# Start-up of the attention phase: order of the first weight loads and projection units, and the lag between score windows and value matmuls in the opening iterations

A Trainium2 kernel in raw Bass for eight cores, reviewed for correctness before it was run.

## The reference

~~~python
import numpy as np
import jax
import jax.numpy as jnp
def _softmax(x, axis=-1):
    return jax.nn.softmax(x, axis=axis)
def _gelu(x):
    return jax.nn.gelu(x, approximate=True)
def _silu(x):
    return jax.nn.silu(x)
def _sigmoid(x):
    return jax.nn.sigmoid(x)
def _layernorm(x, axis=-1, eps=1e-5):
    m = jnp.mean(x, axis=axis, keepdims=True)
    v = jnp.var(x, axis=axis, keepdims=True)
    return (x - m) / jnp.sqrt(v + eps)
def _scatter_add(tgt, idx, src, axis=0):
    return tgt.at[idx].add(src)
def _segment_sum(src, seg, n):
    return jax.ops.segment_sum(src, seg, n)
kernel_name = 'mk_seq_postln_d1_jaxref_1024_1cb6d5'
def setup_inputs(seed: int = 0):
    np.random.seed(seed)
    _w = jnp.asarray
    def _L0_attn_setup():
        import jax, jax.numpy as jnp
        import numpy as np
        NUM_HEADS = 16
        key = jax.random.key(seed)
        kx, kq, kk, kv = jax.random.split(key, 4)
        N, S, D = (2, 4096, 1024)
        scale = 1.0 / np.sqrt(D)
        x = jax.random.normal(kx, (N, S, D), dtype=jnp.float32)
        Wq = jax.random.normal(kq, (D, D), dtype=jnp.float32) * scale
        Wk = jax.random.normal(kk, (D, D), dtype=jnp.float32) * scale
        Wv = jax.random.normal(kv, (D, D), dtype=jnp.float32) * scale
        return {'x': x, 'Wq': Wq, 'Wk': Wk, 'Wv': Wv}
    _L0_attn_in = _L0_attn_setup()
    def _L0_ffn_setup():
        import jax, jax.numpy as jnp
        import numpy as np
        HIDDEN = 1024
        NUM_EXPERTS = 16
        TOP_K = 6
        EPS = 1e-10
        key = jax.random.key(seed)
        k1, k2, k3, k4 = jax.random.split(key, 4)
        tokens = jax.random.normal(k1, (4, 2048, HIDDEN), dtype=jnp.float32)
        bound = 1.0 / np.sqrt(HIDDEN)
        router_w = jax.random.uniform(k2, (NUM_EXPERTS, HIDDEN), jnp.float32, -bound, bound)
        router_b = jax.random.uniform(k3, (NUM_EXPERTS,), jnp.float32, -bound, bound)
        expert_w = jax.random.normal(k4, (NUM_EXPERTS, HIDDEN, HIDDEN), dtype=jnp.float32) / np.sqrt(HIDDEN)
        return {'tokens': tokens, 'router_w': router_w, 'router_b': router_b, 'expert_w': expert_w}
    _L0_ffn_in = _L0_ffn_setup()
    _d = {
        "L0_attn_x": _L0_attn_in["x"],
        "L0_attn_Wq": _L0_attn_in["Wq"],
        "L0_attn_Wk": _L0_attn_in["Wk"],
        "L0_attn_Wv": _L0_attn_in["Wv"],
        "L0_ffn_router_w": _L0_ffn_in["router_w"],
        "L0_ffn_router_b": _L0_ffn_in["router_b"],
        "L0_ffn_expert_w": _L0_ffn_in["expert_w"],
    }
    _x0 = _d["L0_attn_x"]
    _d["L0_attn_x"] = jax.random.normal(jax.random.fold_in(jax.random.key(seed), 1), (4, 4096, 1024), dtype=_x0.dtype)
    del _x0
    return _d
def reference(L0_attn_x, L0_attn_Wq, L0_attn_Wk, L0_attn_Wv, L0_ffn_router_w, L0_ffn_router_b, L0_ffn_expert_w):
    def _L0_attn_ref(x, Wq, Wk, Wv):
        import jax, jax.numpy as jnp
        import numpy as np
        NUM_HEADS = 16
        N, S, D = x.shape
        H = NUM_HEADS
        hd = D // H
        q = (x @ Wq.T).reshape(N, S, H, hd).transpose(0, 2, 1, 3)
        k = (x @ Wk.T).reshape(N, S, H, hd).transpose(0, 2, 1, 3)
        v = (x @ Wv.T).reshape(N, S, H, hd).transpose(0, 2, 1, 3)
        energy = jnp.einsum('nhqd,nhkd->nhqk', q, k)
        attn = jax.nn.softmax(energy / jnp.sqrt(jnp.float32(hd)), axis=3)
        out = jnp.einsum('nhql,nhld->nhqd', attn, v)
        return out.transpose(0, 2, 1, 3).reshape(N, S, D)
    def _L0_ffn_ref(tokens, router_w, router_b, expert_w):
        import jax, jax.numpy as jnp
        import numpy as np
        HIDDEN = 1024
        NUM_EXPERTS = 16
        TOP_K = 6
        EPS = 1e-10
        B, S, H = tokens.shape
        E = expert_w.shape[0]
        T = B * S
        logits = jnp.einsum('bsh,eh->bse', tokens, router_w) + router_b
        probs = jax.nn.softmax(logits, axis=-1)
        top_p, top_i = jax.lax.top_k(probs, TOP_K)
        top_p = top_p / (jnp.sum(top_p, axis=-1, keepdims=True) + EPS)
        x = tokens.reshape(T, H)
        flat_i = top_i.reshape(T, TOP_K)
        flat_p = top_p.reshape(T, TOP_K)
        gate = jnp.zeros((T, E), dtype=flat_p.dtype)
        gate = gate.at[jnp.arange(T)[:, None], flat_i].add(flat_p)
        acc = jnp.maximum(jnp.sum(gate, axis=-1), EPS)
        out = jnp.zeros_like(x)
        for e in range(E):
            out = out + x @ expert_w[e] * gate[:, e:e + 1]
        out = (out / acc[:, None]).reshape(B, S, H)
        out = out + EPS * jnp.sum(top_p, axis=-1, keepdims=True)
        return out
    x = L0_attn_x
    x = _layernorm(x + _L0_attn_ref(x, L0_attn_Wq, L0_attn_Wk, L0_attn_Wv), axis=-1)
    x = _layernorm(x + _L0_ffn_ref(x, L0_ffn_router_w, L0_ffn_router_b, L0_ffn_expert_w), axis=-1)
    return x
~~~

## The kernel before

This version passed the check below.

Parts that the change does not touch are left out, as marked.

~~~python
import numpy as np
import ml_dtypes
import concourse.bass as bass
import concourse.mybir as mybir
from concourse.bass_utils import run_bass_kernel_spmd
dt = mybir.dt
AF = mybir.ActivationFunctionType
ALU = mybir.AluOpType
AX = mybir.AxisListType
BF16 = ml_dtypes.bfloat16
D = 1024
SQ = 4096
TOK = 2048
NE = 16
CH = 8
NPAIR = 8
NSEC = SQ // 512
NKC = SQ // 128
NQB = TOK // 256
NT = TOK // 128
WPB = NKC // 2
LEAD = 3
WARM = 42
NWIN = NPAIR * NQB * WPB
EPS_LN = 1e-5
EPS_MOE = 1e-10
ABSENT = 256.0
SLOTS = 64
NPE = NE // 2
NU = NPE * NT
VW = 66
RING = 6
class Line:
    def __init__(self, sem):
        self.sem = sem
        self.n = 0
        self.fns = []
        self.passed = {}
    def do(self, fn):
        self.fns.append(fn)
    def tick(self, fn):
        self.n += 1
        self.fns.append(lambda e: fn(e).then_inc(self.sem, 1))
        return (self.sem, self.n)
    def wait(self, token):
        if token is None:
            return
        sem, v = token
        if self.passed.get(id(sem), 0) >= v:
            return
        self.passed[id(sem)] = v
        self.fns.append(lambda e: e.wait_ge(sem, v))
def build():
    nc = bass.Bass("TRN2", target_bir_lowering=False)
    d_xs = nc.dram_tensor("xs", [NSEC, 128, 4096], dt.float32, kind="ExternalInput").ap()
    d_xtm = nc.dram_tensor("xtm", [TOK, D], dt.float32, kind="ExternalInput").ap()
    d_wp = nc.dram_tensor("wp", [NPAIR, 128, 3072], dt.float32, kind="ExternalInput").ap()
    d_rw = nc.dram_tensor("rw", [128, CH * NE], dt.float32, kind="ExternalInput").ap()
    d_rb = nc.dram_tensor("rb", [128, 2 * NE], dt.float32, kind="ExternalInput").ap()
    d_ew = nc.dram_tensor("ew", [NE, 128, CH * D], dt.float32, kind="ExternalInput").ap()
    d_cb = nc.dram_tensor("cb", [128, 384], dt.bfloat16, kind="ExternalInput").ap()
    d_ci = nc.dram_tensor("ci", [128, 144], dt.float32, kind="ExternalInput").ap()
    d_y = nc.dram_tensor("y", [TOK, D], dt.float32, kind="ExternalOutput").ap()
    cms = []
    def alloc(name, shape, dtype, psum=False):
        cm = nc.psum_tensor(name, shape, dtype) if psum else nc.sbuf_tensor(name, shape, dtype)
        cms.append(cm)
        return cm.__enter__()
    def mksem(name):
        cm = nc.semaphore(name)
        cms.append(cm)
        return cm.__enter__()
    CB = alloc("s_CB", [128, 384], dt.bfloat16)
    CI = alloc("s_CI", [128, 144], dt.float32)
    idb, before, ones = CB[:, 0:128], CB[:, 128:256], CB[:, 256:384]
    rwb = alloc("s_rwb", [128, CH * NE], dt.bfloat16)
    rb2 = alloc("s_rb2", [128, 2 * NE], dt.float32)
    XT = alloc("s_XT", [128, NSEC * 4096], dt.bfloat16)
    ACC = alloc("s_ACC", [128, NT * D], dt.float32)
    KV = alloc("s_KV", [128, 2 * (SQ + NKC * 2 * VW + TOK)], dt.bfloat16)
    WP = alloc("s_WP", [128, 2 * 3072], dt.bfloat16)
    PR = alloc("s_PR", [128, RING * 1024], dt.bfloat16)
    X1B = alloc("s_X1B", [128, 2 * D], dt.bfloat16)
    OB = alloc("s_OB", [128, 264], dt.float32)
    TMP = alloc("s_TMP", [128, 256], dt.float32)
    RZ = alloc("s_RZ", [128, 4], dt.float32)
    GT = alloc("s_GT", [128, NT * NE], dt.float32)
    RK = alloc("s_RK", [128, NT * NE], dt.float32)
    CNT = alloc("s_CNT", [1, NT * NE], dt.float32)
    G3 = alloc("s_G3", [128, NT * NE * 3], dt.bfloat16)
    SB = alloc("s_SB", [128, 2 * NE], dt.bfloat16)
    GR = alloc("s_GR", [128, 2 * NE], dt.float32)
    GS = alloc("s_GS", [128, 4], dt.float32)
    OGS = alloc("s_OGS", [128, 1], dt.float32)
    FLG = alloc("s_FLG", [1, 2 * NPE], dt.int32)
    EP2 = alloc("s_EP2", [128, NT], dt.float32)
    ST = alloc("s_ST", [128, 12], dt.float32)
    MV = alloc("s_MV", [128, NT * 2], dt.float32)
    LV = alloc("s_LV", [128, NT], dt.float32)
    RS = alloc("s_RS", [128, NT], dt.float32)
    LG = alloc("s_LG", [128, 32], dt.float32)
    EX = alloc("s_EX", [128, 64], dt.float32)
    SL = alloc("s_SL", [128, 32], dt.float32)
    M8 = alloc("s_M8", [128, 16], dt.float32)
    SM = alloc("s_SM", [128, 20], dt.float32)
    PS = alloc("s_PS", [128, 4096], dt.float32, psum=True)
    def bank(i, w=512):
        return PS[:, i * 512: i * 512 + w]
    def kt_buf(c):
        return KV[:, (c % 2) * SQ: (c % 2 + 1) * SQ]
    VOFF = 2 * SQ
    VSZ = NKC * 2 * VW
    def v_buf(c):
        return KV[:, VOFF + (c % 2) * VSZ: VOFF + (c % 2 + 1) * VSZ]
    QOFF = VOFF + 2 * VSZ
    def q_buf(c):
        return KV[:, QOFF + (c % 2) * TOK: QOFF + (c % 2 + 1) * TOK]
    def w_buf(c, m):
        o = (c % 2) * 3072 + m * 1024
        return WP[:, o: o + 1024]
    def xsec(s):
        return XT[:, s * 4096: (s + 1) * 4096]
    def acc(t, lo=0, hi=D):
        return ACC[:, t * D + lo: t * D + hi]
    EWB = [XT[:, 16384:24576], XT[:, 24576:32768], KV[:, 0:8192], KV[:, 8192:16384]]
    gC = mksem("gC")
    gK = mksem("gK")
    gQ = mksem("gQ")
    gX = [mksem(f"gX{s}") for s in range(NSEC)]
    gW = [mksem("gW0"), mksem("gW1")]
    gE = [mksem(f"gE{i}") for i in range(4)]
    yA = [mksem(f"yA{i}") for i in range(NQB)]
    yO = mksem("yO")
    T = Line(mksem("tS"))
    V = Line(mksem("vS"))
    S = Line(mksem("sS"))
    G = Line(mksem("pS"))
    Y = Line(mksem("yS"))
    def load(line, dst, src, sem):
        line.do(lambda e: e.dma_start(out=dst, in_=src).then_inc(sem, 16))
    def vdrain():
        V.do(lambda v: v.drain())
    w_tok = {}
    x_tok = {}
    def load_w(c, gate=None):
        G.wait(gate)
        load(G, WP[:, (c % 2) * 3072: (c % 2 + 1) * 3072], d_wp[c], gW[c % 2])
        for m in range(3):
            w_tok[(c, m)] = (gW[c % 2], 16 * (c // 2 + 1))
    load(G, WP[:, 0:1024], d_wp[0][:, 0:1024], gK)
    w_tok[(0, 0)] = (gK, 16)
    for s in range(NSEC):
        load(G, xsec(s), d_xs[s], gX[s])
        x_tok[s] = (gX[s], 16)
        if s == 0:
            load(G, WP[:, 1024:2048], d_wp[0][:, 1024:2048], gQ)
            w_tok[(0, 1)] = (gQ, 16)
            load(G, WP[:, 2048:3072], d_wp[0][:, 2048:3072], gW[0])
            w_tok[(0, 2)] = (gW[0], 16)
    load_w(1)
    load(G, rwb[:, :], d_rw, gC)
    load(G, CB[:, :], d_cb, gC)
    load(G, CI[:, :], d_ci, gC)
    load(G, rb2[:, :], d_rb, gC)
    const_tok = (gC, 64)
    x0_tok = {}
    Y.wait(x_tok[NSEC - 2])
    for t in range(NT):
        load(Y, acc(t), d_xtm[t * 128:(t + 1) * 128, :], yA[t // 2])
        x0_tok[t // 2] = (yA[t // 2], 32)
    T.wait(V.tick(lambda v: v.memset(PR[:, 0:512], 0.0)))
    for _ in range(WARM):
        T.do(lambda t: t.matmul(PS[:, 0:512], PR[:, 0:128], PR[:, 0:512], start=True, stop=True))
    V.do(lambda v: v.memset(KV[:, VOFF:VOFF + 2 * VSZ], 1.0))
    vdrain()
    free = {b: [] for b in range(8)}
    fill_banks = [[7, 2, 3]]
    fu = [0]
    k_tok, q_tok, v_tok = {}, {}, {}
    unfinished = [False]
    def claim(b):
        for tok in free[b]:
            T.wait(tok)
    def fill_bank():
        b = fill_banks[0][fu[0] % len(fill_banks[0])]
        fu[0] += 1
        claim(b)
        return b
    def unit_kq(c, s, m):
        b = fill_bank()
        T.wait(w_tok[(c, m)])
        T.wait(x_tok[s])
        for dc in range(CH):
            def mm(t, dc=dc):
                return t.matmul(bank(b), w_buf(c, m)[:, dc * 128:(dc + 1) * 128],
                                xsec(s)[:, dc * 512:(dc + 1) * 512],
                                start=(dc == 0), stop=(dc == CH - 1))
            unfinished[0] = dc < CH - 1
            if dc < CH - 1:
                T.do(mm)
            else:
                done = T.tick(mm)
            if dc < CH - 1:
                yield 1
        V.wait(done)
        dst = (kt_buf(c) if m == 0 else q_buf(c))[:, s * 512:(s + 1) * 512]
        tok = V.tick(lambda v: v.tensor_copy(dst, bank(b)))
        free[b] = [tok]
        (k_tok if m == 0 else q_tok)[(c, s)] = tok
        yield 1
    def unit_v(c, s):
        b = fill_bank()
        T.wait(w_tok[(c, 2)])
        T.wait(x_tok[s])
        for tt in range(4):
            for dc in range(CH):
                def mm(t, dc=dc, tt=tt):
                    return t.matmul(
                        PS[:, b * 512 + tt * 128: b * 512 + (tt + 1) * 128],
                        xsec(s)[:, dc * 512 + tt * 128: dc * 512 + (tt + 1) * 128],
                        w_buf(c, 2)[:, dc * 128:(dc + 1) * 128],
                        start=(dc == 0), stop=(dc == CH - 1))
                if (tt, dc) != (3, CH - 1):
                    T.do(mm)
                else:
                    done = T.tick(mm)
                unfinished[0] = (tt, dc) != (3, CH - 1)
                if dc % 4 == 3 and unfinished[0]:
                    yield 1
        V.wait(done)
        dst = v_buf(c).rearrange("p (k h w) -> p k h w", h=2, w=VW)[:, s * 4:(s + 1) * 4, :, 0:64]
        src = bank(b).rearrange("p (k h w) -> p k h w", h=2, w=64)
        tok = V.tick(lambda v: v.tensor_copy(dst, src))
        free[b] = [tok]
        v_tok[(c, s)] = tok
        yield 1
    def run(unit):
        for _ in unit:
            pass
    act = {}
    pending = []
    def fill(steps):
        while steps > 0:
            if not pending:
                break
            if next(pending[0], None) is None:
                pending.pop(0)
                continue
            steps -= 1
            if not unfinished[0]:
                break
    def next_up(units):
        i = 1 if unfinished[0] else 0
        pending[i:i] = units
    def settle():
        while unfinished[0]:
            next(pending[0])
    def need(table, key):
        while key not in table:
            if next(pending[0], None) is None:
                pending.pop(0)
        return table[key]
    order = [(0, qb, 4 * s + 2 * k) for s in range(NSEC) for qb in range(LEAD) for k in range(2)]
    order += [(c, qb, 2 * w) for c in range(NPAIR) for qb in range(NQB) for w in range(WPB)
              if c > 0 or qb >= LEAD]
    NLEAD = LEAD * WPB
    EARLY = NLEAD - 8
    def slot_of(n):
        return n % 2 if n < NLEAD + 2 else (n - NLEAD - 2) % 3
    def acc_bank(c, qb):
        return (6, 4, 5)[qb] if c == 0 and qb < LEAD else 6
    def scores(n):
        c, qb, kc = order[n]
        i = slot_of(n)
        claim(2 * i)
        claim(2 * i + 1)
        T.wait(need(k_tok, (c, kc // 4)))
        T.wait(need(q_tok, (c, qb // 2)))
        for k in range(2):
            for h in range(2):
                def mm(t, h=h, k=k):
                    rows = slice(h * 64, (h + 1) * 64)
                    o = (2 * i + h) * 512 + k * 256
                    return t.matmul(PS[:, o:o + 256],
                                    kt_buf(c)[rows, (kc + k) * 128:(kc + k + 1) * 128],
                                    q_buf(c)[rows, qb * 256:(qb + 1) * 256],
                                    start=True, stop=True, tile_position=(h * 64, 0))
                if (k, h) == (1, 1):
                    done = T.tick(mm)
                else:
                    T.do(mm)
        S.wait(done)
        act[n] = S.tick(lambda s: s.activation(
            PR[:, (n % RING) * 1024:(n % RING + 1) * 1024],
            PS[:, i * 1024:(i + 1) * 1024], AF.Exp, bias=-3.0, scale=0.125))
        free[2 * i] = free[2 * i + 1] = [act[n]]
    def values(n):
        c, qb, kc = order[n]
        T.wait(act[n])
        T.wait(need(v_tok, (c, kc // 4)))
        ab = acc_bank(c, qb)
        if kc == 0:
            claim(ab)
        for k in range(2):
            for h in range(2):
                for q in range(2):
                    def mm(t, h=h, q=q, k=k):
                        o = ab * 512 + (h * 2 + q) * VW
                        p = (n % RING) * 1024 + h * 512 + k * 256 + q * 128
                        v0 = ((kc + k) * 2 + h) * VW
                        return t.matmul(PS[:, o:o + 65], PR[:, p:p + 128],
                                        v_buf(c)[:, v0:v0 + 65],
                                        start=(kc + k == 0 and h == 0 and q == 0),
                                        stop=(kc + k == NKC - 1), skip_group_check=True)
                    if kc + k == NKC - 1 and h == 1 and q == 1:
                        epilogue(c, qb, T.tick(mm))
                    else:
                        T.do(mm)
    epi_tok = {}
    def epilogue(c, qb, done):
        ob = OB[:, :]
        vdrain()
        V.wait(done)
        ab = acc_bank(c, qb)
        tok = V.tick(lambda v: v.tensor_copy(
            ob.rearrange("p (g w) -> p g w", w=VW)[:, :, 0:65],
            bank(ab, 264).rearrange("p (g w) -> p g w", w=VW)[:, :, 0:65]))
        free[ab] = [tok]
        epi_tok[(c, qb)] = tok
        V.wait(x0_tok[qb])
        o = ob.rearrange("p (h q w) -> p h q w", h=2, w=VW)
        rz = RZ[:, :].rearrange("p (h q) -> p h q", h=2)
        tmp = TMP[:, :].rearrange("p (h q w) -> p h q w", h=2, w=64)
        a = ACC[:, qb * 2 * D:(qb + 1) * 2 * D].rearrange("p (q w) -> p q w", q=2)
        vdrain()
        V.do(lambda v: v.reciprocal(rz, o[:, :, :, 64]))
        vdrain()
        for h in range(2):
            V.do(lambda v, h=h: v.tensor_tensor(
                tmp[:, h], o[:, h, :, 0:64],
                rz[:, h].unsqueeze(2).to_broadcast([128, 2, 64]), ALU.mult))
        vdrain()
        for h in range(2):
            lo = (2 * c + h) * 64
            V.do(lambda v, h=h, lo=lo: v.tensor_tensor(
                a[:, :, lo:lo + 64], tmp[:, h], a[:, :, lo:lo + 64], ALU.add))
    xa_tok, x1_tok, x1t_tok, gate_tok, mv_tok, rs_tok = {}, {}, {}, {}, {}, {}
    def mv(t, k):
        return MV[:, t * 2 + k: t * 2 + k + 1]
    def stats(t):
        vdrain()
        for k in range(2):
            V.do(lambda v, k=k: v.bn_stats(ST[:, k * 6:(k + 1) * 6], acc(t, k * 512, (k + 1) * 512)))
        vdrain()
        mv_tok[t] = V.tick(lambda v: v.bn_aggr(MV[:, t * 2: t * 2 + 2], ST[:, :]))
    def rstd(t, n):
        S.wait(mv_tok[t + n - 1])
        var = MV[:, t * 2:(t + n) * 2].rearrange("p (i k) -> p i k", k=2)[:, :, 1]
# ... lines 359 to 377 left out
    def turn1(t, half):
# ... lines 379 to 381 left out
        for cc in range(4):
# ... lines 383 to 386 left out
            if cc < 3:
                T.do(mm)
            else:
                done = T.tick(mm)
        unfinished[0] = False
# ... lines 392 to 402 left out
    def logits(qb):
        b = fill_bank()
        T.wait(x1t_tok[qb * 2 + 1])
        for i in range(2):
            t = qb * 2 + i
            for dc in range(CH):
# ... lines 409 to 413 left out
                if (i, dc) != (1, CH - 1):
                    T.do(mm)
                else:
                    done = T.tick(mm)
        V.wait(done)
        V.wait(const_tok)
        V.wait(ex_tok[qb - 1] if qb else None)
        free[b] = [V.tick(lambda v: v.tensor_tensor(LG[:, :], bank(b, 2 * NE), rb2[:, :], ALU.add))]
        l3 = LG[:, :].rearrange("p (i e) -> p i e", i=2)
# ... lines 423 to 435 left out
    def router_exp(qb):
        S.wait(lg_tok[qb])
        S.wait(gate_tok[qb - 2] if qb > 1 else None)
        ex_tok[qb] = S.tick(lambda s: s.activation(ex(qb), LG[:, :], AF.Exp, bias=0.0, scale=1.0))
    def gating(qb):
# ... lines 441 to 457 left out
        yield
        V.wait(gate_tok[qb - 1] if qb else None)
        G.wait(rank_tok[qb - 1] if qb else None)
        V.do(lambda v: v.reduce_sum(sm(3), m3[:, :, 0:6], axis=AX.X))
        top = V.tick(lambda v: v.tensor_tensor(s3, e3, m3[:, :, 5:6].to_broadcast([128, 2, NE]),
# ... lines 463 to 532 left out
    OXS, OPUT, OPT = WP[:, 3072:4096], WP[:, 4480:4608], PR[:, 4608:4736]
# ... lines 534 to 624 left out
    def run_expert(u):
# ... lines 626 to 629 left out
        for jh in range(2):
# ... lines 631 to 633 left out
            done = e_end[u] = all_mms(expert_mms(p, jh, b, xs(u)))
            if jh == 0 and pending:
                run(pending.pop(0))
            S.wait(done)
            S.wait(gs_tok[u])
            S.wait(sc_tok.get((u - 2, 1)))
            hi_tok[(u, jh)] = S.tick(lambda s, h=h, b=b: s.activation(
                hi(u)[:, h], bank(b), AF.Copy, bias=0.0, scale=GS[:, u % 4:u % 4 + 1]))
            V.wait(hi_tok[(u, jh)])
            V.wait(sc_tok.get((u - 2, 1)))
            lo_tok[(u, jh)] = V.tick(lambda v, h=h, b=b: v.scalar_tensor_tensor(
                lo(u)[:, h], bank(b), GS[:, u % 4:u % 4 + 1], hi(u)[:, h], ALU.mult, ALU.subtract))
            free[b] = [lo_tok[(u, jh)]]
    def put_back(u):
        p, t = seq[u]
        T.wait(pt_tok[u])
        for jh in range(2):
            T.wait(lo_tok[(u, jh)])
            claim(OB2[jh])
            sc_tok[(u, jh)] = all_mms(back_mms(jh, pts(u), hi(u), lo(u)))
            V.wait(sc_tok[(u, jh)])
            V.wait(xa_tok[t])
            a = acc(t, jh * 512, (jh + 1) * 512)
            if p == 0:
                tok = V.tick(lambda v, a=a, jh=jh: v.scalar_tensor_tensor(
                    a, bank(OB2[jh]), EP2[:, t:t + 1], a, ALU.add, ALU.add))
            else:
                tok = V.tick(lambda v, a=a, jh=jh: v.tensor_tensor(a, bank(OB2[jh]), a, ALU.add))
            free[OB2[jh]] = [tok]
    flag_tok = []
    def flags():
        cnt = CNT[:, :].rearrange("o (t p i) -> o p t i", t=NT, i=2)
        def row(ap):
            return ap.rearrange("o (p t) -> o p t", t=NT)
        mx, over, bits = TMP[0:1, 0:NU], OB[0:1, 0:NU], OB[0:1, NU:2 * NU]
        V.do(lambda v: v.tensor_reduce(row(mx), cnt, axis=AX.X, op=ALU.max))
        vdrain()
        V.do(lambda v: v.tensor_scalar(over, mx, SLOTS + 0.5, None, ALU.is_gt))
        vdrain()
        V.do(lambda v: v.reduce_sum(EX[0:1, 0:NPE], row(over), axis=AX.X))
        V.do(lambda v: v.tensor_tensor(
            row(bits), row(over), CI[0:1, 128:128 + NT].unsqueeze(1).to_broadcast([1, NPE, NT]),
            ALU.mult))
        vdrain()
        V.do(lambda v: v.reduce_sum(EX[0:1, NPE:2 * NPE], row(bits), axis=AX.X))
        vdrain()
        flag_tok.append(V.tick(lambda v: v.tensor_copy(FLG[:, :], EX[0:1, 0:2 * NPE])))
    oT, oV, oS, oG, oC, oE, oP, oA = (
        mksem(n) for n in ("oT", "oV", "oS", "oG", "oC", "oE", "oP", "oA"))
    V.do(lambda v: v.sem_inc(oP, 1))
    V.do(lambda v: v.sem_inc(oA, 1))
    many_reg, tile_reg = {}, {}
    def spill(p, u):
        h0, l0 = hi(u + 1), lo(u + 1)
        def newest(tokens):
            latest = {}
            for sem, v in tokens:
                latest[id(sem)] = (sem, max(v, latest.get(id(sem), (sem, 0))[1]))
            return list(latest.values())
        to_gather = newest(tok for b in (GB, GB + 1, MB) for tok in free[b])
        to_run = newest([tok for b in YB + OB2 for tok in free[b]]
                        + [e_tok[2 * p], e_tok[2 * p + 1]])
        back = sc_tok[(u - 1, 1)]
        for line in (T, V, S, G):
            line.wait(flag_tok[0])
        def many(e):
            if id(e) not in many_reg:
                many_reg[id(e)] = e.alloc_register(f"many{len(many_reg)}")
            e.reg_load(many_reg[id(e)], FLG[0:1, p:p + 1])
            return many_reg[id(e)]
        def tiles(e, work):
            if id(e) not in tile_reg:
                k = len(tile_reg)
                tile_reg[id(e)] = (e.alloc_register(f"tiles{k}"), e.alloc_register(f"tile{k}"))
            word, part = tile_reg[id(e)]
            e.reg_load(word, FLG[0:1, NPE + p:NPE + p + 1])
            def among(t0, t1):
                e.reg_alu(part, word, (1 << t1) - (1 << t0), ALU.bitwise_and)
                with e.If_ne(part, 0):
                    if t1 - t0 == 1:
                        work(e, t0)
                    else:
                        among(t0, (t0 + t1) // 2)
                        among((t0 + t1) // 2, t1)
            among(0, NT // 2)
            among(NT // 2, NT)
        def gpsimd(e):
            n = many(e)
            with e.If_ne(n, 0):
                tiles(e, take_tile)
        def take_tile(e, t):
            e.tensor_copy(OX, x1b(t))
            e.tensor_copy(OG3, G3[:, (t * NE + 2 * p) * 3:(t * NE + 2 * p + 2) * 3])
            for i in range(2):
                col = t * NE + 2 * p + i
                ins = e.tensor_scalar(OPUT[:, i * SLOTS:(i + 1) * SLOTS], CI[:, SLOTS:2 * SLOTS],
                                      RK[:, col:col + 1], None, ALU.is_equal)
            ins.then_inc(oG, 1)
            e.wait_ge(oC, 1)
            e.sem_clear(oC)
        def tensor(e):
            n = many(e)
            with e.If_ne(n, 0):
                for sem, v in to_gather:
                    e.wait_ge(sem, v)
                with e.Fori(0, n):
                    e.wait_ge(oP, 1)
                    e.sem_clear(oP)
                    e.wait_ge(oG, 1)
                    e.sem_clear(oG)
                    for mm in gather_mms(OX, OPUT) + turn_mms(OG3, OPUT):
                        ins = mm(e)
                    ins.then_inc(oT, 1)
                    for sem, v in to_run:
                        e.wait_ge(sem, v)
                    e.wait_ge(oS, 1)
                    e.sem_inc(oC, 1)
                    for jh in range(2):
                        for mm in expert_mms(p, jh, YB[jh], OXS):
                            ins = mm(e)
                        ins.then_inc(oT, 1)
                    for jh in range(2):
                        e.wait_ge(oV, 2 + jh)
                        for mm in back_mms(jh, OPT, h0, l0):
                            ins = mm(e)
                        ins.then_inc(oT, 1)
                    e.sem_inc(oE, 1)
        def vector(e):
            n = many(e)
            with e.If_ne(n, 0):
                tiles(e, one_tile)
        def one_tile(e, t):
            e.wait_ge(oS, 1)
            e.reduce_sum(OGS[:, :], PS[:, MB * 512 + 128: MB * 512 + 131],
                         axis=AX.X).then_inc(oV, 1)
            for jh in range(2):
                e.wait_ge(oS, 2 + jh)
                h = slice(jh * 512, (jh + 1) * 512)
                e.scalar_tensor_tensor(l0[:, h], bank(YB[jh]), OGS[:, :], h0[:, h],
                                       ALU.mult, ALU.subtract).then_inc(oV, 1)
            for jh in range(2):
                e.wait_ge(oT, 4 + jh)
                a = acc(t, jh * 512, (jh + 1) * 512)
                e.tensor_tensor(a, bank(OB2[jh]), a, ALU.add)
            e.drain()
            e.wait_ge(oE, 2)
            for sem in (oT, oV, oS, oE):
                e.sem_clear(sem)
            e.sem_inc(oP, 1)
            e.sem_inc(oA, 1)
        def scalar(e):
            n = many(e)
            with e.If_ne(n, 0):
                e.wait_ge(*back)
                with e.Fori(0, n):
                    e.activation(LG[0:1, 0:1], EX[0:1, 0:1], AF.Copy, bias=0.0, scale=1.0)
                    e.wait_ge(oA, 1)
                    e.sem_clear(oA)
                    e.wait_ge(oT, 1)
                    e.activation(OXS, PS[:, GB * 512: GB * 512 + 1024], AF.Copy, bias=0.0, scale=1.0)
                    e.activation(OPT, bank(MB, 128), AF.Copy, bias=0.0, scale=1.0).then_inc(oS, 1)
                    e.wait_ge(oV, 1)
                    for jh in range(2):
                        e.wait_ge(oT, 2 + jh)
                        h = slice(jh * 512, (jh + 1) * 512)
                        e.activation(h0[:, h], bank(YB[jh]), AF.Copy, bias=0.0,
                                     scale=OGS[:, :]).then_inc(oS, 1)
                    e.sem_inc(oE, 1)
        G.do(gpsimd)
        T.do(tensor)
        V.do(vector)
        S.do(scalar)
        added = V.tick(lambda v: v.drain())
        for b in OB2:
            free[b] = free[b] + [added]
    def normal2(t):
        line = G if t < NT - 2 else V
        line.wait(rs_tok[t])
        Y.wait(line.tick(lambda e: e.tensor_scalar(acc(t), acc(t), mv(t, 0), RS[:, t:t + 1],
                                                   ALU.subtract, ALU.mult)))
        load(Y, d_y[t * 128:(t + 1) * 128, :], acc(t), yO)
    NQS = NQB // 2
    AHEAD = (1, 2, 2, 3, 3, 4, 4)
    def proj_units(c):
        own = range(AHEAD[c - 1], NQS) if c else ()
        return ([unit_kq(c, s, 1) for s in own]
                + [u for s in range(NSEC) for u in (unit_kq(c + 1, s, 0), unit_v(c + 1, s))]
                + [unit_kq(c + 1, s, 1) for s in range(AHEAD[c])])
    per_pair = NQB * WPB
    last0 = (NPAIR - 1) * per_pair
    for qb in range(NQB):
        base = (last0 + (qb + 1) * WPB) // 2 + 2
        for i in range(2):
            t = qb * 2 + i
            at(base + i, lambda t=t: stats(t))
            at(base + 4 + i, lambda t=t: normal1(t))
        at(base + 3, lambda qb=qb: rstd(qb * 2, 2))
        for off, i, half in ((5, 0, 0), (6, 0, 1), (9, 1, 0), (10, 1, 1)):
            at(base + off, lambda t=qb * 2 + i, half=half: pending.append(turn1(t, half)))
        at(base + 11, lambda qb=qb: pending.append(logits(qb)))
    pending.extend([unit_kq(0, 0, 0), unit_kq(0, 0, 1), unit_v(0, 0), unit_kq(0, 1, 0),
                    unit_v(0, 1), unit_kq(0, 1, 1)])
    pending.extend(u for s in range(2, NSEC) for u in (unit_kq(0, s, 0), unit_v(0, s)))
    pending.extend(unit_kq(0, s, 1) for s in range(2, NQB // 2))
    for _ in range(3):
        run(pending.pop(0))
    fill_banks[0] = [7]
    todo = []
    for m in range(NWIN // 2):
        step[0] = m
        n = 2 * m
        c = n // per_pair
        r = n % per_pair
        if n == EARLY:
            pending.extend(proj_units(0))
        if r == 4 and 0 < c < NPAIR - 1:
            pending.extend(proj_units(c))
        for k in range(2):
            scores(n + k)
            todo.append(n + k)
        ended = False
        while todo and todo[0] <= n - 2:
            c_, qb_, kc_ = order[todo[0]]
            if ended and kc_ == 0:
                break
            ended = kc_ == NKC - 2
            values(todo.pop(0))
        fill(8 if n < EARLY else 4 if c == 0 and m % 5 < 2 else 3)
        if m == NWIN // 2 - 4:
            for u in range(3):
                place(u)
        for fn in later.pop(m, []):
            fn()
        if r == per_pair // 2 and c + 2 < NPAIR:
            assert (c, NSEC - 1) in v_tok and (c, NQS - 1) in q_tok
            load_w(c + 2, (T.sem, T.n))
        if n == last0 - 2:
            while pending:
                run(pending.pop(0))
            load_e(0, [(T.sem, T.n)])
            load_e(1)
    gather(0)
    while todo:
        values(todo.pop(0))
    att_end = (T.sem, T.n)
    load_e(2, [att_end])
    load_e(3)
    settle()
    gather(1)
    at_end = {p: max(u for u in range(NU) if seq[u][0] == p) for p in range(NPE)}
    for u in range(NU):
        p, t = seq[u]
        run_expert(u)
        if u + 2 < NU:
            gather(u + 2)
        if u + 3 < NU:
            place(u + 3)
        if p == NPE - 1 and t > 1:
            stats(t - 2)
        if u > 0:
            put_back(u - 1)
        if p == NPE - 1 and t > 2:
            rstd(t - 3, 1)
            normal2(t - 3)
        for k in range(2):
            step[0] = NWIN // 2 + 2 * u + k
            for fn in later.pop(step[0], []):
                fn()
        if u == at_end[p] and p < NPE - 1:
            spill(p, u)
            if p == NPE - 2:
                spill(p + 1, u)
        for q in range(NPE - 2):
            if u == at_end[q] + 1:
                for i in range(2):
                    load_e(2 * q + 4 + i, [e_end[u]])
    put_back(NU - 1)
    for t in (NT - 3, NT - 2, NT - 1):
        if t > NT - 3:
            stats(t)
        rstd(t, 1)
        normal2(t)
    Y.wait((yO, 16 * NT))
    G.wait((yO, 16 * NT))
    with nc.Block() as block:
        @block.sync
        def _(e):
            for fn in Y.fns:
                fn(e)
        @block.gpsimd
        def _(e):
            for fn in G.fns:
                fn(e)
        @block.tensor
        def _(e):
            for fn in T.fns:
                fn(e)
        @block.vector
        def _(e):
            for fn in V.fns:
                fn(e)
        @block.scalar
        def _(e):
            for fn in S.fns:
                fn(e)
    for cm in cms[::-1]:
        cm.__exit__(None, None, None)
    return nc
_NC = None
def kernel(L0_attn_x, L0_attn_Wq, L0_attn_Wk, L0_attn_Wv,
           L0_ffn_router_w, L0_ffn_router_b, L0_ffn_expert_w):
    global _NC
    x = np.ascontiguousarray(np.asarray(L0_attn_x, dtype=np.float32))
    def by_pair(w):
        wt = np.asarray(w, np.float32).T.reshape(CH, 128, NPAIR, 128)
        return wt.transpose(2, 1, 0, 3)
    wp = np.ascontiguousarray(np.stack(
        [by_pair(L0_attn_Wk), by_pair(L0_attn_Wq), by_pair(L0_attn_Wv)], axis=2
    ).reshape(NPAIR, 128, 3072))
    rw = np.ascontiguousarray(np.asarray(L0_ffn_router_w, np.float32).T.reshape(
        CH, 128, NE).transpose(1, 0, 2).reshape(128, CH * NE))
    rb = np.ascontiguousarray(np.broadcast_to(
        np.tile(np.asarray(L0_ffn_router_b, np.float32), 2), (128, 2 * NE)))
    ew = np.ascontiguousarray(np.asarray(L0_ffn_expert_w, np.float32).reshape(
        NE, CH, 128, D).transpose(0, 2, 1, 3).reshape(NE, 128, CH * D))
    cb = np.concatenate([np.eye(128), np.triu(np.ones((128, 128)), 1), np.ones((128, 128))],
                        axis=1).astype(BF16)
    ci = np.ascontiguousarray(np.broadcast_to(np.concatenate(
        [np.arange(128) - ABSENT, 2.0 ** np.arange(NT)]).astype(np.float32), (128, 144)))
    in_maps = []
    for core in range(8):
        n, h = core // 2, core % 2
        own = x[n, h * TOK:(h + 1) * TOK]
        other = x[n, (1 - h) * TOK:(2 - h) * TOK]
        xa = np.concatenate([own, other], axis=0).reshape(NSEC, 512, CH, 128)
        in_maps.append({
            "xs": np.ascontiguousarray(xa.transpose(0, 3, 2, 1).reshape(NSEC, 128, 4096)),
            "xtm": np.ascontiguousarray(own),
            "wp": wp, "rw": rw, "rb": rb, "ew": ew, "cb": cb, "ci": ci,
        })
    if _NC is None:
        _NC = build()
    res = run_bass_kernel_spmd(_NC, in_maps, core_ids=list(range(8)))
    out = np.concatenate([r["y"] for r in res.results], axis=0)
    return out.reshape(4, SQ, D)
~~~

## The change

The change shortens the time before the first score matmuls and exponentials. The V slice of the first pair's weights is loaded after the second section of x, so that section arrives earlier. Only the first K and Q units run before the window loop; the second Q unit moves up and the first V unit moves into the loop. Value matmuls trail the scores by a longer lag in the opening windows, so TensorE can issue six windows of scores before it needs V.

~~~diff
--- before.py
+++ after.py
@@ -154,8 +154,9 @@
         x_tok[s] = (gX[s], 16)
         if s == 0:
             load(G, WP[:, 1024:2048], d_wp[0][:, 1024:2048], gQ)
             w_tok[(0, 1)] = (gQ, 16)
+        if s == 1:
             load(G, WP[:, 2048:3072], d_wp[0][:, 2048:3072], gW[0])
             w_tok[(0, 2)] = (gW[0], 16)
     load_w(1)
     load(G, rwb[:, :], d_rw, gC)
@@ -830,13 +831,13 @@
         at(base + 3, lambda qb=qb: rstd(qb * 2, 2))
         for off, i, half in ((5, 0, 0), (6, 0, 1), (9, 1, 0), (10, 1, 1)):
             at(base + off, lambda t=qb * 2 + i, half=half: pending.append(turn1(t, half)))
         at(base + 11, lambda qb=qb: pending.append(logits(qb)))
-    pending.extend([unit_kq(0, 0, 0), unit_kq(0, 0, 1), unit_v(0, 0), unit_kq(0, 1, 0),
-                    unit_v(0, 1), unit_kq(0, 1, 1)])
+    pending.extend([unit_kq(0, 0, 0), unit_kq(0, 0, 1), unit_kq(0, 1, 1), unit_v(0, 0),
+                    unit_kq(0, 1, 0), unit_v(0, 1)])
     pending.extend(u for s in range(2, NSEC) for u in (unit_kq(0, s, 0), unit_v(0, s)))
     pending.extend(unit_kq(0, s, 1) for s in range(2, NQB // 2))
-    for _ in range(3):
+    for _ in range(2):
         run(pending.pop(0))
     fill_banks[0] = [7]
     todo = []
     for m in range(NWIN // 2):
@@ -851,15 +852,15 @@
         for k in range(2):
             scores(n + k)
             todo.append(n + k)
         ended = False
-        while todo and todo[0] <= n - 2:
+        while todo and todo[0] <= n - (2 if n > 4 else 4):
             c_, qb_, kc_ = order[todo[0]]
             if ended and kc_ == 0:
                 break
             ended = kc_ == NKC - 2
             values(todo.pop(0))
-        fill(8 if n < EARLY else 4 if c == 0 and m % 5 < 2 else 3)
+        fill(0 if n == 0 else 8 if n < EARLY else 4 if c == 0 and m % 5 < 2 else 3)
         if m == NWIN // 2 - 4:
             for u in range(3):
                 place(u)
         for fn in later.pop(m, []):
~~~

## The check

The check is the build for the chip, then a run in the instruction-level simulator with its race detector on. The run must end, and the outputs must be finite and agree with the reference within bounds. The ways it can end:

A. it passes
B. a data race: two accesses to the same memory (SBUF, PSUM or DRAM) that nothing orders, a PSUM bank conflict among them
C. a semaphore race: a wait that different increments can meet, or an increment or clear that is not ordered with a wait and can change what the wait sees
D. deadlock or hang: instructions wait on each other for ever, whether the build finds the cycle, the simulator stops, or the run times out
E. NaN or inf turns up in an output or on the way
F. wrong values: finite, but they differ from the reference by more than the check allows
G. a read of memory that was never written or still holds another tile's data, or an access out of bounds
H. the build refuses the kernel: no space, an operand or instruction that the hardware rules do not allow, or a check of the builder such as low-precision accumulation
I. the chip stops the program with an error

## The review, before the run

**PR ring (least trusted).** `RING = 6`, and window n's exponentials go to `PR[:, (n % RING) * 1024:(n % RING + 1) * 1024]`. ScalarE writes the slot and TensorE reads it in `values(n)`.

The read-after-write side is explicit: `T.wait(act[n])`. The write-after-read side has no token. `scores(n)` claims PSUM banks only, and the activation waits only on `done`, the tick of its own score matmuls. A slot is safe to overwrite only if `values(n - 6)` stands before `scores(n)` in TensorE's program, because matmuls complete in order.

Old lag, `todo[0] <= n - 2`:
- n=2 issues values 0.
- n=4 issues values 1 and 2.
- n=6 issues scores 6 and 7, which need values 0 and 1. Both are already issued.

New lag, `n - (2 if n > 4 else 4)`:
- n=0 has bound -4 and issues nothing.
- n=2 has bound -2 and issues nothing.
- n=4 has bound 0, since `n > 4` is false. It issues values 0 only.
- n=6 first issues scores 6 and scores 7. Only then, with bound 4, does it issue values 1 to 4.

Window 6 reuses slot 0, and values 0 is ahead of it, so that is safe. Window 7 uses slot 7 % 6 = 1, which still holds window 1's probabilities.

On TensorE the order is scores(7), then values(1). ScalarE starts `act[7]` once scores(7) ticks and writes `PR[:, 1024:2048]`. TensorE goes straight on to the eight matmuls of values(1), which read `PR[:, 1024:2048]`.

The waits in force do not order the two:
- values(1) waits for `act[1]`, which is long past.
- `claim` before scores(7) waits for `act[5]`.
- `act[7]` waits for nothing after scores(7).

The write and the read are therefore unordered. If the write lands first, window 1 uses window 7's probabilities (keys 768–1023) against V of keys 256–511. A lag of 4 with pairs of windows needs one more slot than the ring has.

From n=8 on, values through n-4 are issued before the scores: scores 8 and 9 need values 2 and 3. This is the only collision.

**Other PSUM banks.** The two units run up front use banks 7 and 2. scores(1) claims bank 2 against the Q copy, and bank 3 is now untouched before it. Later units use bank 7 and claim the previous copy. Accumulators 6, 4 and 5 are first written by values 0, 2 and 4, after no other use. Safe.

**Dependencies on units.** `fill(8)` at n=2 completes `unit_kq(0, 1, 1)` in 8 yields, so scores(4), with qb=2, finds `q_tok[(0, 1)]`. At n=4, `need(v_tok, (0, 0))` drops the exhausted generator and runs `unit_v(0, 0)` to its copy. `fill(8)` then runs `unit_kq(0, 1, 0)`, which scores(6) needs. No cycle.

**Weight load.** The V slice still raises gW[0] to 16, and `load_w(2)` still raises it to 32 behind its gate. Moving it after `xsec(1)` changes no count. TensorE reads it only after `T.wait(w_tok[(c, 2)])`.

**Uninitialised reads.** The V buffer's ones are set and drained before any V copy. PR slots are all written before their first reading. Safe.

**Numerics, operands, space.** No instruction, dtype or allocation changes. The ones column makes a corrupted window normalise consistently, so the damage is finite and confined to 256 of 4096 keys for one head pair and query block. It may even stay within tolerance.

A 2%, B 90%, C 1%, D 1%, E 0.5%, F 4%, G 1%, H 0.4%, I 0.1%.

Forecast: B.

## The result

The version failed with a data race.

~~~text
RaceCondition: Single-core race (core 0)
WRITE(s_PR) without proper synchronization with prior op READ(s_PR) which is PE instruction #147, but this WRITE is only synchronized with PE instructions through #146.
Prior Instruction I-2552 :  PE Matmult out=[dt.float32@s_PS_set+3072:[[4096, 128], [1, 65]]] in=[dt.bfloat16@s_KV_set+8456:[[20736, 128], [1, 65]], dt.bfloat16@s_PR_set+1024:[[6144, 128], [1, 128]]] start_tensor_calc=False stop_tensor_calc=False tile_size=(128, 128) tile_position=(0, 0) 
Current Instruction I-34699 : ACT Activation out=[dt.bfloat16@s_PR_set+1024:[[6144, 128], [1, 1024]]] in=[dt.float32@s_PS_set+1024:[[4096, 128], [1, 1024]], -3, 0.125, 0] func=ActivationFunctionType.Exp  update:S[sS]++1
~~~

## The repair

A later version passed the same check. Against the failing version:

~~~diff
--- before.py
+++ after.py
@@ -847,19 +847,19 @@
         r = n % per_pair
         if n == EARLY:
             pending.extend(proj_units(0))
         if r == 4 and 0 < c < NPAIR - 1:
             pending.extend(proj_units(c))
         for k in range(2):
             scores(n + k)
             todo.append(n + k)
         ended = False
-        while todo and todo[0] <= n - (2 if n > 4 else 4):
+        while todo and todo[0] <= n - (2 if n > 4 else 3):
             c_, qb_, kc_ = order[todo[0]]
             if ended and kc_ == 0:
                 break
             ended = kc_ == NKC - 2
             values(todo.pop(0))
         fill(0 if n == 0 else 8 if n < EARLY else 4 if c == 0 and m % 5 < 2 else 3)
         if m == NWIN // 2 - 4:
             for u in range(3):
                 place(u)
~~~

## Why

**The fault.** Two lines act together: `RING = 6` and the new bound in `while todo and todo[0] <= n - (2 if n > 4 else 4):`.

Window n's exponentials go to slot `n % RING` of PR. The activation waits only for its own scores, through `S.wait(done)`. No token says that the earlier values matmuls have finished with the slot. The slot is therefore safe only if `values(n - 6)` stands before the last matmul of `scores(n)` in TensorE's program.

In a trip, `scores(n)` and `scores(n + 1)` come before any values call. At the start of trip n, values through `n - 5` must already be issued. The previous trip, n - 2, issues values up to `(n - 2) - lag`. So the lag may be at most 3; the new line uses 4 when n is 4.

- Trips 0 and 2 have bounds -4 and -2 and issue no values.
- Trip 4 has bound 0 and issues values(0) only.
- Trip 6 issues scores(6) and scores(7), then values(1).

Window 7 writes slot 1. TensorE reads slot 1 for window 1 only after the tick that releases that write.

**The tool's message.** The write is at `s_PR_set+1024`, which is slot 1. The activation's input is `s_PS_set+1024`, which is score buffer 1.

The prior read uses `s_KV_set+8456`. `VOFF` is 8192, so the offset is 264 = 4 × `VW`, which gives kc = 2, k = 0, h = 0. Its output at 3072 is bank 6, the accumulator of qb 0. That is the first matmul of values(1).

Counting TensorE's matmuls in code order gives the numbers as well:
- Warm-up is 42, and the first two units add 16, making 58.
- Scores 0–3 add 16 (74), and the unit filled in trip 2 adds 8 (82).
- Scores 4 and 5 add 8 (90), `unit_v(0, 0)` adds 32 (122), and values(0) adds 8 (130).
- The unit filled in trip 4 adds 8 (138), and scores 6 and 7 add 8 (146).

The last score matmul of window 7 is number 146, and the first of values(1) is 147. The tool says "only synchronized with PE instructions through #146" and names #147. The tool reports the write as the current operation and the read as the prior one, although the code records the activation in `scores(7)`, before `values(1)`.

**The repair.** Only one constant changes, from 4 to 3 for n ≤ 4. Trip 0 gets -3 and trip 2 gets -1, so both still issue nothing. Trip 4 gets 1 and issues values(0) and values(1). The V units needed are the same, because both windows use `(0, 0)` of `v_tok`.

Trip 6 then finds slots 0 and 1 already read in program order before scores(6) and scores(7). The tick that `act[7]` waits on now comes after values(1). This restores the ordering rather than hiding it from the checker.

**What has nothing to do with it.** The moved V weight load, the reordered units, `for _ in range(2)` and `fill(0 if n == 0 ...)` all remain in the repaired version, which passed.

**Not settled.** The simulator stopped at the race, so nothing shows whether the output would have been wrong.

## On a chip

Yes, it is a real hazard: the engines run in parallel and only semaphores order them, as the Trainium skill's architecture overview states, and no wait in the code orders this write after this read. If ScalarE wrote first, window 1's values would use window 7's probabilities, giving finite wrong sums. Whether TensorE would usually win depends on timing and was not run.

## The review in hindsight

The deciding step was treating PR as a ring with no write-after-read token and asking which values call must precede each scores call. Listing the trips with the new bound then gave "It issues values 0 only" for n=4 and the collision of window 7 with window 1 in slot 1. The tool names that same write and read.

One statement was too broad: "From n=8 on, values through n-4 are issued before the scores". The break `if ended and kc_ == 0` stops a trip early when the previous values call closed a query block. Trip 50 is one such case: it issues values(47) and breaks before values(48), so trip 52 starts with values only through n-5. That is exactly what scores 52 and 53 need, so the conclusion "This is the only collision" stands, but with no slot to spare there. The review did not check that branch.

## What to carry to other kernels

When a change lengthens the lag between a producer and a consumer, find every ring between them and see what actually protects reuse: a semaphore token, or only the program order of one engine. If it is program order, check that the writer waits on a later instruction of that engine and that the engine completes these instructions in order, and derive the greatest lag from the ring size and from how many items are produced before the consumer's turn in a trip; here six slots and two windows per trip allow a lag of at most 3. Write out the first few trips with real numbers, and include early exits from the consumer loop, since they use up the same slack.
